# A change to a kernel

A Trainium2 kernel in Tile. Each change is traced through the code before it is run; then its result is given, and at the end why.

## The inputs

From the reference program:

~~~python
kernel_name = 'mk_conv_preact_d2_conv_nchw256_f8a961'
def setup_inputs(seed: int = 0):
    np.random.seed(seed)
    _w = jnp.asarray
    def _rec_inputs():
        import jax
        import jax.numpy as jnp
        _gk = jax.random.key(seed)
        x = -0.0002928 + 1 * jax.random.normal(jax.random.fold_in(_gk, 1), (4, 256, 64, 64), jnp.float32)
        return x
    x = _rec_inputs()
    def _L0_conv_setup():
        import jax, jax.numpy as jnp
        import numpy as np
        from jax import lax
        NUM_HEADS = 8
        HEAD_DIM = 32
        DIM = NUM_HEADS * HEAD_DIM
        SR = 2
        B, H, W = (4, 64, 64)
        key = jax.random.key(seed)
        ks = jax.random.split(key, 6)
        x = jax.random.normal(ks[0], (B, DIM, H, W), dtype=jnp.float32)
        Wq = jax.random.normal(ks[1], (DIM, DIM), dtype=jnp.float32) * (1.0 / np.sqrt(DIM))
        Wk = jax.random.normal(ks[2], (DIM, DIM, SR, SR), dtype=jnp.float32) * (1.0 / np.sqrt(DIM * SR * SR))
        Wv = jax.random.normal(ks[3], (DIM, DIM, SR, SR), dtype=jnp.float32) * (1.0 / np.sqrt(DIM * SR * SR))
        rel_h = jax.random.normal(ks[4], (1, NUM_HEADS, HEAD_DIM, 1, H // SR), dtype=jnp.float32)
        rel_w = jax.random.normal(ks[5], (1, NUM_HEADS, HEAD_DIM, W // SR, 1), dtype=jnp.float32)
        return {'x': x, 'Wq': Wq, 'Wk': Wk, 'Wv': Wv, 'rel_h': rel_h, 'rel_w': rel_w}
    _L0_conv_all = _L0_conv_setup()
    _L0_conv_in = {k: v for k, v in _L0_conv_all.items() if k in ('Wq', 'Wk', 'Wv', 'rel_h', 'rel_w', )}
    del _L0_conv_all
    def _L1_conv_setup():
        import jax, jax.numpy as jnp
        import numpy as np
        from jax import lax
        DIM = 256
        NUM_HEADS = 8
        AREA = 4
        HEAD_DIM = DIM // NUM_HEADS
        def _conv1x1(x, w, b):
            return jnp.einsum('bchw,oc->bohw', x, w) + b[None, :, None, None]
        def _dwconv7(x, w, b):
            y = lax.conv_general_dilated(x, w, window_strides=(1, 1), padding=[(3, 3), (3, 3)], dimension_numbers=('NCHW', 'OIHW', 'NCHW'), feature_group_count=x.shape[1])
            return y + b[None, :, None, None]
        key = jax.random.key(seed)
        ks = jax.random.split(key, 7)
        B, C, H, W = (4, DIM, 64, 64)
        x = jax.random.normal(ks[0], (B, C, H, W), dtype=jnp.float32)
        s = 0.02
        w_qkv = jax.random.normal(ks[1], (3 * C, C), dtype=jnp.float32) * s
        b_qkv = jnp.zeros((3 * C,), dtype=jnp.float32)
        w_pe = jax.random.normal(ks[2], (C, 1, 7, 7), dtype=jnp.float32) * s
        b_pe = jnp.zeros((C,), dtype=jnp.float32)
        w_proj = jax.random.normal(ks[3], (C, C), dtype=jnp.float32) * s
        b_proj = jnp.zeros((C,), dtype=jnp.float32)
        return {'x': x, 'w_qkv': w_qkv, 'b_qkv': b_qkv, 'w_pe': w_pe, 'b_pe': b_pe, 'w_proj': w_proj, 'b_proj': b_proj}
    _L1_conv_all = _L1_conv_setup()
    _L1_conv_in = {k: v for k, v in _L1_conv_all.items() if k in ('w_qkv', 'b_qkv', 'w_pe', 'b_pe', 'w_proj', 'b_proj', )}
    del _L1_conv_all
    return {
        "x": x,
        "L0_conv_Wq": _L0_conv_in["Wq"],
        "L0_conv_Wk": _L0_conv_in["Wk"],
        "L0_conv_Wv": _L0_conv_in["Wv"],
        "L0_conv_rel_h": _L0_conv_in["rel_h"],
        "L0_conv_rel_w": _L0_conv_in["rel_w"],
        "L1_conv_w_qkv": _L1_conv_in["w_qkv"],
        "L1_conv_b_qkv": _L1_conv_in["b_qkv"],
        "L1_conv_w_pe": _L1_conv_in["w_pe"],
        "L1_conv_b_pe": _L1_conv_in["b_pe"],
        "L1_conv_w_proj": _L1_conv_in["w_proj"],
        "L1_conv_b_proj": _L1_conv_in["b_proj"],
    }
~~~

## The kernel

This version passes the check below. Parts that the changes do not touch are left out, as marked.

~~~python
from collections import deque
from contextlib import ExitStack
import concourse.bass as bass
import concourse.tile as tile
from concourse import mybir
from concourse.masks import make_identity
from concourse._compat import with_exitstack
FP = mybir.dt.float32
I32 = mybir.dt.int32
AF = mybir.ActivationFunctionType
ALU = mybir.AluOpType
AX = mybir.AxisListType
# ... lines 13 to 19 left out
RA = HH // NAREA
MK = 1024
NKT = MK // P
# ... lines 23 to 25 left out
HALO = 3
# ... lines 27 to 30 left out
TY, TX, NY, XT, NP, TC = 16, 2, 4, WW // 2 + 4, 88, 8
# ... lines 32 to 39 left out
BLOCKS = [("A", b) for b in range(B)] + [("B", b) for b in range(B)]
UNITS = 2 * NCH
PHASES = -(-2 * len(BLOCKS) * UNITS * NKT // 3)
# ... lines 43 to 60 left out
):
# ... lines 62 to 64 left out
    pool = ctx.enter_context(tc.tile_pool(name="work", bufs=1))
    psum = ctx.enter_context(tc.tile_pool(name="psum", bufs=1, space=bass.MemoryType.PSUM))
# ... lines 67 to 131 left out
        return psum.tile([P, 2, CH], FP, tag=f"s{n}", name=name, bufs=1)
    turn, banks = [0], ["m0", "m1"]
# ... lines 134 to 136 left out
    def ps_side(name):
        if now[0] < 0:
            return ps_pair(name)[:, 0, :]
        return psum.tile([P, CH], FP, tag=banks[1], name=name, bufs=1)
    plan = {}
    def at(g, j, f):
        g, j = g + int(j // NKT), int(j % NKT)
        plan.setdefault((g, j), []).append(f)
    side, quick = deque(), deque()
    now, last = [-1], len(BLOCKS) * UNITS * NKT
    phase = [0]
    upcoming, held = [], []
    def task(parts, f, *args, due, ready=None):
        side.append([parts, f(*args), False, ready, due * NKT])
    def task_at(step, parts, f, *args, due, ready=None, lag=1):
        expected = [step * 2 // 3 + 1 + lag, parts]
        upcoming.append(expected)
        def give():
            upcoming.remove(expected)
            task(parts, f, *args, due=due, ready=ready)
        at(0, step, give)
    def supply():
        far = 24
        comes = [0] * (far + 1)
        chained = 0
        for parts, _, started, ready, _ in side:
            if started or ready is None or ready():
                comes[0] += parts
            elif ready.__name__ == "chained":
                chained += 5
                comes[min(chained, far)] += parts
            else:
                comes[1] += parts
        for when, parts in upcoming:
            if when - phase[0] <= far:
                comes[max(when - phase[0], 1)] += parts
        total, least = 0, 4.0
        for h in range(far):
            total += comes[h]
            least = min(least, total / max(1, (h + 1) * 13 / 16))
        return least
    def choose():
        if not begun():
            able = [n for n, (_, _, _, ready, _) in enumerate(side) if ready is None or ready()]
            if not able:
                return False
            n = min(able, key=lambda n: side[n][4])
            mine = side[n]
            del side[n]
            side.appendleft(mine)
        return True
    def pressure():
        total, most = 0, 0.0
        for parts, _, started, ready, due in sorted(side, key=lambda t: t[4]):
            if started or ready is None or ready():
                total += parts
                most = max(most, total / max((due - now[0]) / 1.5 - 1, 1))
# ... lines 194 to 201 left out
    def need(made, key):
        while key not in made:
            choose()
            advance()
        return made[key]
    def begun():
        return bool(side) and side[0][2]
# ... lines 209 to 212 left out
    def later(token, f, start=0, first=False):
        if now[0] < 0:
            f()
            norm_done[token] = -2
        else:
            norms_left.insert(0 if first else len(norms_left), (token, f, start))
    def norm_next(token=None):
        for n, (of, f, start) in enumerate(norms_left):
            if (of == token) if token else start <= phase[0]:
                del norms_left[n]
                f()
                norm_done[of] = phase[0]
# ... lines 225 to 229 left out
    def normed(*token):
        def ready():
            return (
                token in norm_done and norm_done[token] < phase[0] and not any(of == token for of, _, _ in norms_left)
            )
        return ready
    def soon(f):
        if now[0] < 0:
            f()
        else:
            quick.append(f)
    stats, norms = {}, {}
    def stats_of(key):
        if key not in stats:
            stats[key] = pool.tile([P, CT, NCH, 6], FP, tag="st", name=f"st_{key[0]}{key[1]}", bufs=2)
        return stats[key]
    def keep_busy(n):
        ps = ps_pair("idle")[:, 0, :P]
        for _ in range(n):
            T.matmul(ps, lhsT=idle, rhs=idle, start=True, stop=True)
    def plan_norm(key, g, j):
        name = f"{key[0]}{key[1]}"
        made = {}
        def aggregate():
            for tag, cols in (("mv", 2), ("gmean", 1), ("dev", 1), ("gvar", 1)):
                shape = [P, CT, cols] if cols > 1 else [P, CT]
                made[tag] = pool.tile(shape, FP, tag=tag, name=f"{tag}_{name}", bufs=2)
            mv = made["mv"]
            for t in range(CT):
                V.bn_aggr(out=mv[:, t, :], in_=stats[key][:, t].rearrange("p c s -> p (c s)"))
        def means():
            mv, mean, dev = made["mv"], made["gmean"], made["dev"]
            ps = ps_side(f"gm_{name}")[:, :CT]
            T.matmul(ps, lhsT=gmat, rhs=mv[:, :, 0], start=True, stop=True)
            S.copy(mean, ps)
            V.tensor_sub(dev, mv[:, :, 0], mean)
            V.tensor_mul(dev, dev, dev)
            V.tensor_add(dev, dev, mv[:, :, 1])
        def variances():
            ps = ps_side(f"gv_{name}")[:, :CT]
            T.matmul(ps, lhsT=gmat, rhs=made["dev"], start=True, stop=True)
            S.activation(made["gvar"], ps, AF.Identity, bias=eps)
            norm = pool.tile([P, 2, CT], FP, tag="norm", name=f"norm_{name}", bufs=8)
            shift, rstd = norm[:, 0, :], norm[:, 1, :]
            G.tensor_tensor(rstd, made["gvar"], neghalf, ALU.pow)
            if key == ("A", 0):
                V.scalar_tensor_tensor(shift, made["gmean"], -1.0, rstd, ALU.mult, ALU.mult)
            else:
                G.tensor_tensor(shift, made["gmean"], rstd, ALU.mult)
                G.tensor_scalar(shift, shift, -1.0, None, ALU.mult)
            norms[key] = shift, rstd
        def quietly(f, n):
            f()
            if key == ("A", 0):
                keep_busy(n)
        if key == ("A", 0):
# ... lines 286 to 292 stand in the diff
                advance()
            quick.popleft()()
        shift, rstd = norms[key]
        if by_vector:
            V.tensor_scalar(dst, src, rstd[:, t : t + 1], shift[:, t : t + 1], ALU.mult, ALU.add)
            return
        S.activation(dst, src, AF.Identity, bias=shift[:, t : t + 1], scale=rstd[:, t : t + 1])
    qs, ks, vs, atts, dens, avs = {}, {}, {}, {}, {}, {}
    spare = []
    def k_tile(key):
        return pool.tile([P, 2, MK], FP, tag="k", name="k_" + "_".join(map(str, key)), bufs=2)
    def v_tile(key):
        return pool.tile([P, NKT, C], FP, tag="v", name="v_" + "_".join(map(str, key)), bufs=2)
    HC = CH // 2
    accs, made_p = {}, {}
    in_bank, bank_count = tc.alloc_semaphore("in_bank"), [0]
    def acc_of(g):
        if g not in accs:
            accs[g] = pool.tile([P, 4, CH], FP, tag="acc", name="acc", bufs=2)
        return accs[g]
    def pair_of(h):
        return slice(2 * (h % 2), 2 * (h % 2) + 2)
    def acc_half(g, u):
        return acc_of(g).rearrange("p (l b) (u n) -> p u b l n", l=2, u=2)[:, u]
    def parts_of(f):
        full, half = (3 * f + 1) // 2, (3 * f // 2 + 1, 0) if f % 2 == 0 else (3 * f // 2, 1)
        return (full if full < last else None), (half if half[0] < last else None)
    def score_product(out, s, h, cols):
        g, j = divmod(s, NKT)
        rows, unit = slice(HD * h, HD * h + HD), units[g]
        return [
            T.matmul(
                out[n : n + WIDE], lhsT=unit[2]()[rows, unit[0], j * P + n : j * P + n + WIDE],
                rhs=unit[1]()[rows, cols], start=True, stop=True,
            )
            for n in range(0, P, WIDE)
        ]
    def scores(f):
        full, half = parts_of(f)
        a, b, c = [ps_banks(n, "s") for n in ((0, 1, 2) if f % 2 == 0 else (0, 2, 1))]
        every = slice(0, CH)
        def half_product(h):
            u = half[1]
            return score_product(
                c[:, h // 2, HC * (h % 2) : HC * (h % 2) + HC], half[0], h, slice(HC * u, HC * u + HC)
            )
        if half is not None:
            for h in (1, 3):
                for first in half_product(h):
                    first.then_inc(in_bank, 1)
# ... lines 343 to 352 left out
        def exp_full(n):
            g, j = divmod(full, NKT)
# ... lines 355 to 360 left out
        def exp_half():
            if half is None:
                return
            (g, j), u = divmod(half[0], NKT), half[1]
# ... lines 365 to 371 left out
    def weighted(s, av, u=None):
        g, j = divmod(s, NKT)
        unit, v = units[g], units[g][3]()
        for h in range(4):
# ... lines 376 to 380 left out
            T.matmul(
                out, lhsT=v[:, j, unit[0] * P + HD * h : unit[0] * P + HD * h + HD], rhs=rhs,
                start=(j == 0 and not u), stop=(j == NKT - 1), skip_group_check=True,
            )
    def add_up(s, n):
        g = s // NKT
# ... lines 387 to 399 left out
    def divide(g, unit):
# ... lines 401 to 409 left out
        made = {}
        def reciprocals():
            rb = made["rb"] = pool.tile([P, CH], FP, tag="rb", name="rb", bufs=1)
# ... lines 413 to 418 left out
        def multiply():
            V.tensor_mul(unit[4]()[:, unit[0], :], avs.pop(g), made["rb"])
        at(*((g + 2, 1) if g < len(units) - 2 else (g + 1, 6)), reciprocals)
        at(g + 2, 6 if g < len(units) - 2 else 0, multiply)
# ... lines 423 to 426 left out
    def plan_a(b, u, prep):
# ... lines 428 to 436 left out
        taps, fetched = {}, {}
        def load(a):
            fetched["a", a] = phase[0] if now[0] >= 0 else -4
# ... lines 440 to 487 left out
                vs[key] = v
        for c in range(NCH):
            at(early + c // 2, 4 * (c % 2), lambda c=c: look(c))
            at(early + c // 2, 4 * (c % 2) + (6 if b == 1 else 8 if b else 3), lambda c=c: add_stats(c))
        plan_norm(key, early + (5 if b > 1 else 4), 1 if b != 1 else 4)
        for a in range(NAREA):
            g = prep + (1 + 3.6 * a if b == 1 else 0.05 + 3.7 * a if b else 6 + 2.2 * a)
            at(0, int(NKT * (g - 2.4)), lambda a=a: load(a))
            for n in range(8):
                at(0, (max(int(NKT * (g - 1.9)), 3) if b else int(NKT * (g - 1.6))) + n, lambda a=a, n=n: later(("taps", b, a), lambda: make_taps(a, n), fetched["a", a] + 4))
            for n in range(2):
                if b == 0 and a and n:
                    held.append((4, make_k, a, n))
                else:
                    task_at(int(NKT * (g + 0.6 * n)), 4, make_k, a, n, due=min(g + 3.7, u) if a < 3 or not n else u + 0.3, ready=normed("taps", b, a))
                task_at(
                    int(NKT * (g + 0.6 * n + 1.2)), 4, make_v, a, n, due=min(g + 4.2, u - 0.2), ready=normed("taps", b, a)
                )
        xcs, hqs, made_q = {}, {}, {}
        def fetch(c):
            fetched["q", c] = phase[0] if now[0] >= 0 else -4
            hqs[c] = load_chunk(b, c, "hq")
        def norm_chunk(c, t):
            normalize(key, hqs[c][:, t, :], hqs[c][:, t, :], t)
        def make_q(c, qd):
            settle(("hq", b, c))
            if qd == 0:
                made_q[c] = pool.tile([P, 2, CH], FP, tag="q", name=f"q0_{b}_{c}", bufs=2)
            hq, ps = hqs[c], ps_side(f"q0ps_{b}_{c}_{qd}")
            for t in range(CT):
                product(
                    ps, lhsT=wq0_sb[:, t, qd * P : (qd + 1) * P], rhs=hq[:, t, :], start=(t == 0), stop=(t == CT - 1)
                )
                if t == 0:
                    yield
            S.copy(made_q[c][:, qd, :], ps)
            if qd == 1:
                qs["A", b, c] = made_q.pop(c)
                hqs.pop(c)
        def load_residual(c):
            xcs[c] = load_chunk(b, c, "xc")
        def add_residual(c):
            V.tensor_add(xcs[c], xcs[c], atts["A", b, c])
        def store_chunk(c):
            xc = xcs.pop(c)
            for t in range(CT):
                V.bn_stats(out=stats_of(("B", b))[:, t, c, :], in_=xc[:, t, :])
            nc.sync.dma_start(xmid[b][c], xc)
        for c in range(NCH):
            g = u + 2 * c
# ... lines 538 to 544 stand in the diff
            at(g + 3, 0, lambda c=c: load_residual(c))
            at(g + 4, 1, lambda c=c: add_residual(c))
            at(g + 4, 2, lambda c=c: store_chunk(c))
        return [
            (
                n % 2,
                lambda n=n: need(qs, ("A", b, n // 2))[:, n % 2, :],
                lambda n=n: need(ks, ("A", b, n % 2)),
                lambda: need(vs, key),
                lambda n=n: att_of(("A", b, n // 2)),
            )
            for n in range(UNITS)
# ... lines 557 to 564 stand in the diff
        def norm(a, t):
            normalize(key, hs[a][:, t, :], hs[a][:, t, :], t)
        kvs, vcs = {}, {}
        def make_k(a, qd, half):
            settle(("hs", b, a))
            if qd == 0 and half == 0:
                kvs["k"] = k_tile(("B", b, a))
            k, ps = kvs["k"], ps_side(f"k1ps_{b}_{a}_{qd}_{half}")
            for t in range(CT):
                product(
                    ps, lhsT=wqkv_sb[:, t, 1, qd * P : (qd + 1) * P],
                    rhs=hs[a][:, t, half * CH : (half + 1) * CH], start=(t == 0), stop=(t == CT - 1),
                )
                if t == 0:
                    yield
            S.activation(
                k[:, qd, :].rearrange("p (r f t x) -> p t r f x", r=4, f=TX, t=4)[:, 2 * half : 2 * half + 2],
                ps.rearrange("p (t r x f) -> p t r f x", t=2, r=4, f=TX), AF.Identity, bias=bqkv_sb[:, 1, qd : qd + 1],
            )
            if qd == 1 and half == 1:
                ks["B", b, a] = k
        def load_v(a, n):
            vcs[a, n] = pool.tile([P, 2, 4 * TX, XT], FP, tag="vc", name=f"vc_{b}_{a}_{n}", bufs=4)
            nc.sync.dma_start(vcs[a, n], vala[b][a][:, :, 2 * n : 2 * n + 2].rearrange("t c h f x -> (t c) h f x"))
        def make_v(a, n):
            if n == 0:
                kvs["v"] = v_tile(("B", b, a))
            v, vc = kvs["v"], vcs.pop((a, n))
            V.transpose(
                out=v[:, :, 2 * n * HD : 2 * (n + 1) * HD].rearrange("p j (h x) -> p h j x", h=2),
                in_=vc[:, :, :, 1 : 1 + WW // TX],
            )
            if n == 3:
                vs["B", b, a] = v
        def make_q(c, qd):
            settle(("hs", b, c // 2))
            if qd == 0:
                kvs["q"] = pool.tile([P, 2, CH], FP, tag="q", name=f"q1_{b}_{c}", bufs=2)
            q, ps = kvs["q"], ps_side(f"q1ps_{b}_{c}_{qd}")
            for t in range(CT):
                product(
                    ps, lhsT=wqkv_sb[:, t, 0, qd * P : (qd + 1) * P],
                    rhs=hs[c // 2][:, t, (c % 2) * CH : (c % 2 + 1) * CH],
                    start=(t == 0), stop=(t == CT - 1),
                )
                if t == 0:
                    yield
            S.activation(q[:, qd, :], ps, AF.Identity, bias=bqkv_sb[:, 0, qd : qd + 1])
            if qd == 1:
                qs["B", b, c] = q
        for a in range(NAREA):
# ... lines 616 to 628 stand in the diff
                task_at(
                    NKT * (u + 2 * c - 2) + 1, 2, make_q, c, qd, due=u + 2 * c - 0.5, ready=normed("hs", b, c // 2)
                )
        rest, made_x = {}, {}
        def load_residual(c):
            made_x[c] = chunk_tile(f"xm_{b}_{c}")
            nc.sync.dma_start(made_x[c], xmid[b][c])
        def load_rest(c, t):
            need(convolved, b)
            if t == 0:
                rest[c] = chunk_tile(f"cv_{b}_{c}")
            cv = rest[c]
            for y in range(c * RC, (c + 1) * RC):
                n, r = y // TY, TY - 1 - y % TY
                nc.sync.dma_start(
                    cv[:, t, :].rearrange("p (f r x) -> p r f x", f=TX, r=RC)[:, y - c * RC],
                    conv[b][t * P : (t + 1) * P, r * TX : (r + 1) * TX, n, :],
                )
        def by_column(a):
            return a.rearrange("p (f q) -> p q f", f=TX)
        def add_conv(c, ts=range(CT)):
            cv, att = rest[c], atts["B", b, c]
            for t in ts:
                V.scalar_tensor_tensor(
                    by_column(cv[:, t, :]), by_column(cv[:, t, :]), bpe_sb[:, t : t + 1],
                    att[:, t, :].rearrange("p (q f) -> p q f", f=TX), ALU.add, ALU.add,
                )
        def project(c, to):
            cv, ps = rest[c], ps_side(f"ops_{b}_{c}_{to}")
            for t in range(CT):
                product(
                    ps, lhsT=wp_sb[:, t, to * P : (to + 1) * P], rhs=cv[:, t, :], start=(t == 0), stop=(t == CT - 1)
                )
                if t == 0:
                    yield
            xm = made_x[c]
            x_to = xm[:, to, :].rearrange("p (q f) -> p q f", f=TX)
            V.scalar_tensor_tensor(x_to, by_column(ps), bproj_sb[:, to : to + 1], x_to, ALU.add, ALU.add)
            if to == 1:
                rest.pop(c)
                nc.sync.dma_start(ov[b][:, :, c * CH : (c + 1) * CH], made_x.pop(c))
        def project_last(c):
            cv, xm, ps = rest[c], made_x[c], [ps_pair("ops")[:, 0, :] for _ in range(CT)]
            for t in range(CT):
                if t == CT - 1:
                    divide(len(units) - 1, units[-1])
                    add_conv(c, [t])
                    for n in range(2):
                        V.tensor_reduce(sums[:, n, len(units) - 1 :], spare[n], AX.X, ALU.add)
                for to in range(CT):
                    product(
                        ps[to], lhsT=wp_sb[:, t, to * P : (to + 1) * P], rhs=cv[:, t, :],
                        start=(t == 0), stop=(t == CT - 1),
                    )
            within = pool.tile([P, 2 * len(units)], FP, tag="p", name="within", bufs=PB)
            V.tensor_scalar(within, sums.rearrange("p k g -> p (k g)"), LIMIT, None, ALU.is_le)
            least = pool.tile([P, 1], FP, tag="least", name="least", bufs=1)
            V.tensor_reduce(least, within, AX.X, ALU.min)
            count = ps_pair("count")[0:1, 0, 0:1]
            T.matmul(count, lhsT=least, rhs=ones[:, 0:1], start=True, stop=True)
            for to in range(CT):
                x_to = xm[:, to, :].rearrange("p (q f) -> p q f", f=TX)
                V.scalar_tensor_tensor(x_to, by_column(ps[to]), bproj_sb[:, to : to + 1], x_to, ALU.add, ALU.add)
                nc.sync.dma_start(ov[b][:, to, c * CH : (c + 1) * CH], xm[:, to, :])
                if to == 0:
                    V.tensor_scalar(bad, count, -1.0, float(P), ALU.mult, ALU.add)
        for c in range(NCH):
            g, j = (u + 2 * c + 4, 1) if b < B - 1 or c < NCH - 2 else (u + 2 * c + 3, 7)
            if b == B - 1 and c == NCH - 1:
                for t in range(CT):
                    at(g - 2, 2 + t, lambda c=c, t=t: load_rest(c, t))
                at(g - 2, 4, lambda c=c: load_residual(c))
                at(g - 1, 1, lambda c=c: add_conv(c, [0]))
# ... lines 702 to 708 stand in the diff
                task_at(NKT * g + j + 2, 2, project, c, to, due=g + (2.2 if b < B - 1 else 3), lag=0)
        return [
            (
                n % 2,
                lambda n=n: need(qs, ("B", b, n // 2))[:, n % 2, :],
                lambda n=n: need(ks, ("B", b, n // 4)),
                lambda n=n: need(vs, ("B", b, n // 4)),
                lambda n=n: att_of(("B", b, n // 2)),
            )
            for n in range(UNITS)
        ]
    def plan_zeros(g):
        def zeros():
            width = vals[0][0].rearrange("f c x -> (f c x)").shape[0] // P
            zero = pool.tile([P, max(3 * width, BY * BX * C // P)], FP, tag="rows", name="zero", bufs=2)
            V.memset(zero, 0.0)
            flat = bands.rearrange("k y x c -> (k y x c)").rearrange("(p n) -> p n", p=P)
            nc.sync.dma_start(flat, zero[:, : flat.shape[1]])
            for b in range(B):
                for lo, hi in ((0, HALO), (HALO + HH, HH + 2 * HALO)):
                    nc.sync.dma_start(
                        vals[b][lo:hi].rearrange("r f c x -> (r f c x)").rearrange("(p n) -> p n", p=P),
                        zero[:, : (hi - lo) * width],
                    )
        def taps():
            tap = pool.tile([NTAP, C], FP, tag="cout", name="tap", bufs=2)
            nc.sync.dma_start(tap, wpe.rearrange("c k -> k c"))
            for n in range(7):
                nc.sync.dma_start(
                    bands[:, TY - 1 : TY + 6, TX + 5 - n, :].rearrange("k y c -> y k c"),
                    tap[n : n + 43 : 7, :].rearrange("y (k c) -> y k c", c=TC),
                )
        made = {}
        def matrices(k, dcs):
            if k not in made:
                made[k] = pool.tile([NP, 2, TY, TX * TC], FP, tag="band", name=f"made_{k}", bufs=2)
            band = made[k]
            for dc in dcs:
                p = NP // 2 * (dc // 2 % 2) + dc % 2
                nc.sync.dma_start(
                    band[p : p + 2 * (TY + 6) - 1 : 2, dc // 4],
                    bass.AP(
                        tensor=bands.tensor, offset=bands.offset + (k * BY * BX + TX + 5 - dc) * TC,
                        ap=[[BX * TC, TY + 6], [BX * TC, TY], [1, TX * TC]],
                    ),
                )
            if TX + 5 in dcs:
                nc.sync.dma_start(mats[k], made.pop(k))
        at(g, 0, zeros)
        at(g, 4, taps)
        for k in range(C // TC):
            for n in range(TX + 6):
                at(g + 1, 6 * k + n, lambda k=k, n=n: matrices(k, [n]))
    stored, convolved, written = {}, {}, [-9, -9]
    def plan_values(b, c, start):
        made = {}
        def load():
            made["at"] = phase[0]
            made["h"] = chunk_tile(f"hv_{b}_{c}")
            nc.sync.dma_start(made["h"], xmid[b][c])
        def norm(t):
            normalize(("B", b), made["h"][:, t, :], made["h"][:, t, :], t)
        def values(t):
            vout = pool.tile([P, RC, TX, XT], FP, tag="vout", name=f"vout_{b}_{c}_{t}", bufs=2)
            written.append(phase[0])
            V.memset(vout[:, :, :, 0], 0.0)
            V.memset(vout[:, :, :, 1 + WW // TX :], 0.0)
            settle(("hv", b, c))
            h = made["h"]
            ps = ps_side(f"vals_ps_{b}_{c}_{t}")
            for tt in range(CT):
                product(
                    ps, lhsT=wqkv_sb[:, tt, 2, t * P : (t + 1) * P], rhs=h[:, tt, :],
                    start=(tt == 0), stop=(tt == CT - 1),
                )
                if tt == 0:
                    yield
            S.activation(
                vout[:, :, :, 1 : 1 + WW // TX], ps.rearrange("p (r x f) -> p r f x", r=RC, f=TX), AF.Identity,
                bias=bqkv_sb[:, 2, t : t + 1],
            )
            for n in range(2):
                nc.sync.dma_start(
                    vala[b][c // 2][2 * (c % 2) + n, :, 4 * t : 4 * t + 4].rearrange("c h f x -> h c (f x)"),
                    vout[:, 4 * n : 4 * n + 4].rearrange("p r f x -> p (r f x)"),
                )
            out = vout.rearrange("p r f x -> p r (f x)")
            for f in range(TX):
                at_row = (1 - f) * (XT - 1)
                nc.sync.dma_start(
                    vals[b][HALO + c * RC : HALO + (c + 1) * RC, f, t * P : (t + 1) * P, :].rearrange("r p x -> p r x"),
                    out[:, :, at_row : at_row + XT],
                )
# ... lines 802 to 810 stand in the diff
                ready=lambda: written[-2] + 4 <= phase[0] and normed("hv", b, c)(), lag=1 + 4 * t,
            )
    loaded = {}
    shares = deque((b, k) for b in range(B) for k in range(C // TC))
    def load_share(must):
# ... lines 816 to 821 stand in the diff
            elif (b, c) not in stored:
                return
        shares.popleft()
        row, size = C * XT, TC * XT
        if b and (b * (C // TC) + k) % 3 == 2:
            place = const.tile([P, 2 * CT * 4 * C], FP, tag="wkv", name=f"share_{b}_{k}")
            n = 2 * NY * size
            xs = place[:NP, :n].rearrange("p (h y c x) -> p h y c x", h=2, y=NY, c=TC)
            band = place[:NP, n : n + 2 * TY * TX * TC].rearrange("p (h y m) -> p h y m", h=2, y=TY)
        else:
            band = pool.tile([NP, 2, TY, TX * TC], FP, tag="band", name=f"band_{b}_{k}", bufs=2)
            xs = pool.tile([NP, 2, NY, TC, XT], FP, tag="rows", name=f"rows_{b}_{k}", bufs=2)
        loaded[b, k] = band, xs, phase[0]
        nc.sync.dma_start(band, mats[k])
        for a in range(4):
            p = NP // 2 * (a % 2)
            nc.sync.dma_start(
                xs[p : p + NP // 2, a // 2].rearrange("p y c x -> p y (c x)")[:, :, : size - 3],
                bass.AP(
                    tensor=vals[b].tensor, offset=vals[b].offset + k * size + a,
                    ap=[[row, NP // 2], [TY * TX * row, NY], [1, size - 3]],
                ),
            )
    def convolve(b, n):
        size = NY * WW // TX
        ps = ps_side(f"conv_ps_{b}_{n}")
        for k in range(2):
            band, xs, _ = loaded.pop((b, 2 * n + k))
            for i in range(2):
                for half in range(2):
                    for m in range(4):
                        T.matmul(
                            ps[HD * m : HD * m + HD, (2 * k + i) * size : (2 * k + i + 1) * size].rearrange(
                                "p (y x) -> p y x", y=NY
                            ),
                            lhsT=band[:, half].rearrange("p y (x c) -> p (y x) c", c=TC)[:, :, 4 * i + m],
                            rhs=xs[:, half, :, 4 * i + m, : WW // TX], start=(half == 0), stop=(half == 1),
                        )
            if k == 0:
                load_share(False)
                yield
        out = pool.tile([P, 4, size], FP, tag="cout", name=f"cout_{b}_{n}", bufs=2)
        S.copy(out.rearrange("p i y -> p (i y)"), ps)
        nc.sync.dma_start(
            conv[b][16 * n : 16 * n + 16].rearrange("(i c) m y x -> (c m) i (y x)", i=4), out
        )
        load_share(False)
        if n == C // 16 - 1:
            convolved[b] = True
        yield
    def plan_conv(b, n, start):
        when = int(start * NKT)
        room = 3 if b else 2
        for _ in range(room if n == 0 else 0):
            at(0, when - 8, lambda: len(loaded) < room and load_share(True))
        def chained():
            return all(k in loaded and loaded[k][2] + 6 <= phase[0] for k in ((b, 2 * n), (b, 2 * n + 1)))
        task_at(when, 2, convolve, b, n, due=start + 2.5, ready=chained, lag=5)
# ... lines 880 to 907 left out
    def accumulate(s, u):
        g = s // NKT
        if g not in weights_left:
            av_of[g] = psum.tile([P, CH], FP, tag=banks[0], name="av", bufs=1)
            weights_left[g] = 2 * NKT
        weighted(s, av_of[g], u)
        weights_left[g] -= 2 if u is None else 1
        if weights_left[g] <= 2 * (NKT - 1):
            opened.add(g)
    def evict(g, count=False):
        if weights_left[g] == 0 and g in av_of:
            if count:
                copies[0] += 1
                return
            avs[g] = pool.tile([P, CH], FP, tag="av", name="av_sb", bufs=2)
            S.copy(avs[g], av_of.pop(g))
    def add_ready():
        for _ in range(len(to_add)):
            s, n = to_add.popleft()
            g = s // NKT
            if s % NKT and g not in opened:
                to_add.append((s, n))
                continue
            if s % NKT and s != last - 1:
                add_up(s, n)
            sums_left[g] = sums_left.get(g, 2 * NKT) - 1
            if sums_left[g] == 0:
                to_divide.append(g)
    def side_parts(budget):
        if not side or not choose():
            return 0
        mine, done = side[0], 0
        while done < budget and side and side[0] is mine:
            advance()
            done += 1
        return done
    def boundary(parts):
        return next((n for n in range(1, len(parts)) if parts[n][0] // NKT != parts[0][0] // NKT), 0)
    for parts, g, *args in held:
        task(parts, g, *args, due=0.6)
    f = step = 0
    before, credit = [], 0.0
    while f < PHASES or before or plan or side or quick or norms_left or to_add or to_divide:
        now[0], phase[0] = step, f
        exps = scores(f) if f < PHASES else [lambda: None] * 3
        mine = []
        if f < PHASES:
            full, half = parts_of(f)
            mine = sorted(([half] if half else []) + [(full, None)], key=lambda b: b[0])
        due = bool(to_divide)
        exps[0]()
        add_ready()
        due = bool(to_divide) if f >= PHASES else due
        exps[1]()
        cut = boundary(before)
# ... lines 963 to 974 stand in the diff
            divisors(g, *([last - 1] if g == final else []))
            if g < final:
                divide(g, units[g])
            else:
                rb = pool.tile([P, CH], FP, tag="p", name="rb", bufs=PB)
                V.reciprocal(rb, dens[g])
                spare.extend((dens.pop(g), rb))
# ... lines 982 to 988 stand in the diff
                parts = side_parts(2)
            elif begun() and side[0][0] % 2:
                parts = side_parts(1)
            elif boundary(mine):
                parts = side_parts(2) if wanted >= 0.9 else 0
# ... lines 994 to 1001 stand in the diff
        if f >= PHASES:
            side_parts(2)
        if quick and f >= PHASES:
            quick.popleft()()
        while step < -(-3 * (f + 1) // 2):
            do(*divmod(step, NKT))
            step += 1
        if before:
            evict(before[-1][0] // NKT, True)
        work = max(parts, done_den)
        force = f >= PHASES or f < 20 or pressure()[0] <= 4
        while norms_left and (force or busy(work, 0.75) <= 0.3 + 0.1 * len(norms_left)) and norm_next():
            copies[0] += 1
            force = f >= PHASES
        behind[0], copies[0] = min(busy(work), 0.4), 0
        if before:
            evict(before[-1][0] // NKT)
        before = mine
        to_add.extend((s, n) for s, u in mine for n in ((0, 1) if u is None else (2 + u,)))
        f += 1
class PairUnit:
    def __init__(self, group, qd, s):
        self.group, self.qd, self.s = group, qd, s
@with_exitstack
def general_path(
    ctx: ExitStack,
    tc: tile.TileContext,
    x: bass.AP,
    wq0: bass.AP,
    wk0: bass.AP,
    wv0: bass.AP,
    relh: bass.AP,
    relw: bass.AP,
    wqkv: bass.AP,
    bqkv: bass.AP,
    wpe: bass.AP,
    bpe: bass.AP,
    wproj: bass.AP,
    bproj: bass.AP,
    out: bass.AP,
):
    nc = tc.nc
    V, S, G, T = nc.vector, nc.scalar, nc.gpsimd, nc.tensor
    const = ctx.enter_context(tc.tile_pool(name="gconst", bufs=1))
    pool = ctx.enter_context(tc.tile_pool(name="gwork", bufs=1))
    psum = ctx.enter_context(tc.tile_pool(name="gpsum", bufs=1, space=bass.MemoryType.PSUM))
    xv = x.rearrange("b (t p) n -> b p t n", p=P)
    ov = out.rearrange("b (t p) n -> b p t n", p=P)
    def load_x(b):
        tiles = []
# ... lines 1052 to 1098 left out
        return psum.tile([P, CH], FP, tag="m", name=name, bufs=1)
    def ps_wide(name):
        return psum.tile([P, 2, CH], FP, tag="s", name=name, bufs=3)
# ... lines 1102 to 1147 left out
        tiles = pair_tiles("k", MK, 6, name)
# ... lines 1149 to 1152 left out
    def v_tile(name):
        v = pool.tile([P, NKT, NH // 2, 3, HD], FP, tag="v", name=name, bufs=2)
        for kt in range(NKT):
# ... lines 1156 to 1159 left out
    def spread_heads(tiles, cols, ps, bias):
        for i in range(4):
# ... lines 1162 to 1165 left out
            elif i < 2:
# ... lines 1167 to 1169 left out
    def project_heads(tiles, cols, w, h, hcols, bias, name, wide=False):
# ... lines 1171 to 1211 left out
    def weighted(u, av, kt, p):
        for i in range(2):
            T.matmul(
                av[64 * i : 64 * i + 64, :], lhsT=u.v[:, kt, 2 * u.qd + i, u.s : u.s + 2, :],
                rhs=p[:, i, :], start=(kt == 0), stop=(kt == NKT - 1),
# ... lines 1217 to 1225 left out
    def attend(groups, side):
# ... lines 1227 to 1235 left out
        for ui, u in enumerate(units):
# ... lines 1237 to 1241 left out
            before = None
            for j in range(NKT):
# ... lines 1244 to 1253 left out
                if before is not None:
                    weighted(u, av, j - 1, before)
                before = p
                upto = (len(todo) * (j + 1)) // NKT
# ... lines 1258 to 1260 left out
            weighted(u, av, NKT - 1, before)
# ... lines 1262 to 1264 left out
    def layer0(b, xs):
# ... lines 1266 to 1310 left out
        hs, qs, atts = {}, {}, {}
        def make_h(a):
            hs[a] = normed(xs, mean, rstd, a * RA, (a + 1) * RA, f"0_{a}")
        def make_q(g, wide=False):
            c, qd = g // 2, g % 2
            qs[g] = pair_tiles("q", CH, 4, f"q0_{g}")
            project_heads(
                qs[g], slice(0, CH), wq0_sb[:, :, qd * P : (qd + 1) * P], hs[c // 2],
# ... lines 1319 to 1348 left out
    def layer1(b, xs, st):
        mean, rstd = group_stats(st, f"1")
        hs, qs, ks, vs, atts, pads, accs = {}, {}, {}, {}, {}, {}, {}
        def rows_of(a):
            return max(0, a * RA - HALO), min(HH, (a + 1) * RA + HALO)
        def make_h(a):
            hs[a] = normed(xs, mean, rstd, *rows_of(a), f"1_{a}")
# ... lines 1356 to 1358 left out
        def make_q(g, wide=False):
            a, half, qd = g // 4, g // 2 % 2, g % 2
            qs[g] = pair_tiles("q", CH, 4, f"q1_{g}")
            project_heads(
                qs[g], slice(0, CH), wqkv_sb[:, :, 0, qd * P : (qd + 1) * P], hs[a],
                own(a, half * CH, CH), bqkv_sb[:, 0, qd : qd + 1], f"q1ps_{g}", wide,
            )
        def make_k(a, qd, half, wide=False):
            if half == 0:
                ks[a, qd] = k_tiles(f"k1_{a}_{qd}")
            project_heads(
                ks[a, qd], slice(half * CH, (half + 1) * CH), wqkv_sb[:, :, 1, qd * P : (qd + 1) * P],
                hs[a], own(a, half * CH, CH), bqkv_sb[:, 1, qd : qd + 1],
                f"k1ps_{a}_{qd}_{half}", wide,
            )
        def make_v(a, m, wide=False):
# ... lines 1375 to 1377 left out
            for n in range(2):
                for t in range(CT):
                    T.matmul(
                        ps[:, n * C : (n + 1) * C], lhsT=hs[a][:, t, own(a, (2 * m + n) * P, P)],
# ... lines 1382 to 1388 left out
        def make_pad(a, t):
# ... lines 1390 to 1393 left out
            for lo in range(r0, r1, 8):
# ... lines 1395 to 1397 left out
                for tt in range(CT):
                    T.matmul(
                        ps[:, :n], lhsT=wqkv_sb[:, tt, 2, t * P : (t + 1) * P],
                        rhs=hs[a][:, tt, (lo - r0) * WW : (hi - r0) * WW],
                        start=(tt == 0), stop=(tt == CT - 1),
                    )
                at = lo - (a * RA - HALO)
                S.activation(
                    pad[:, at : at + hi - lo, HALO : HALO + WW],
# ... lines 1407 to 1530 left out
~~~

## The check

Each version is built for the chip and then run in the instruction-level simulator with its race detector on. The run must end, and the outputs must be finite and agree with the reference within bounds. A version can fail by a data race, a semaphore race, a deadlock, NaN or inf, wrong values, a read of memory that it has not written, or a refusal by the build. The simulator fills memory that was never written with NaN and refuses most reads of bytes that still belong to an earlier tile. Tile gives a tile its slot at its first write; tiles of one tag take their slots in the order in which the code first writes them, while other ready work may be reordered; a deadlock over slots is found when the kernel is built.

## Change 1, to the kernel above

~~~diff
--- before.py
+++ after.py
@@ -286,7 +286,7 @@
             at(g - 1, 0, lambda: keep_busy(44))
         at(g, j, aggregate)
         at(g, j + 1, lambda: soon(lambda: quietly(means, 4)))
-        at(g, j + 3, lambda: soon(lambda: quietly(variances, 10)))
+        at(g, j + (6 if g >= 0 else 3), lambda: soon(lambda: quietly(variances, 10)))
     def normalize(key, dst, src, t, by_vector=False):
         while key not in norms:
             while begun():
@@ -538,7 +538,7 @@
             at(g - 3, 4, lambda c=c: fetch(c))
             for t in range(CT):
                 at(g - 2, 1 + 2 * t, lambda c=c, t=t: later(
-                    ("hq", b, c), lambda: norm_chunk(c, t), fetched["q", c] + 4, True
+                    ("hq", b, c), lambda: norm_chunk(c, t), fetched["q", c] + 5, True
                 ))
             for qd in range(2):
                 task_at(NKT * (g - 2) + 4, 2, make_q, c, qd, due=g - 0.3, ready=normed("hq", b, c))
@@ -557,8 +557,9 @@
         ]
     def plan_b(b, u):
         key = ("B", b)
-        hs = {}
+        hs, since = {}, {}
         def load(a):
+            since[a] = phase[0]
             hs[a] = pool.tile([P, CT, TA], FP, tag="h", name=f"h1_{b}_{a}", bufs=3)
             for half in range(2):
                 nc.sync.dma_start(hs[a][:, :, half * CH : (half + 1) * CH], xmid[b][2 * a + half])
@@ -616,13 +617,13 @@
             g = u + 4 * a
             at(g - 6, 3, lambda a=a: load(a))
             for t in range(CT):
-                at(g - 5, 2 + 3 * t, lambda a=a, t=t: later(("hs", b, a), lambda: norm(a, t), 0, True))
+                at(g - 5, 2 + 3 * t, lambda a=a, t=t: later(("hs", b, a), lambda: norm(a, t), since[a] + 6, True))
             for n in range(4):
                 task_at(
                     NKT * (g - 4) + 1 + 4 * n, 2, make_k, a, n // 2, n % 2, due=g - 0.4, ready=normed("hs", b, a)
                 )
             for n in range(4):
-                at(g - 3, 1 + 2 * n, lambda a=a, n=n: load_v(a, n))
+                at(g - 4, 3 + 2 * n, lambda a=a, n=n: load_v(a, n))
                 at(g - 2, 1 + 2 * n, lambda a=a, n=n: make_v(a, n))
         for c in range(NCH):
             for qd in range(2):
@@ -702,7 +703,7 @@
                 at(g - 1, 3, lambda c=c: project_last(c))
                 continue
             for t in range(CT):
-                at(g - 2, 7 + 4 * t, lambda c=c, t=t: load_rest(c, t))
+                at(g - 2, 5 + 3 * t, lambda c=c, t=t: load_rest(c, t))
             at(g - 1, 6, lambda c=c: load_residual(c))
             at(g, j, lambda c=c: add_conv(c))
             for to in range(CT):
@@ -802,9 +803,9 @@
             if t == CT - 1:
                 stored[b, c] = True
         when = int(start * NKT)
-        at(0, when - 3, load)
+        at(0, when - 5, load)
         for t in range(CT):
-            at(0, when + 5 + t, lambda t=t: later(("hv", b, c), lambda: norm(t), made["at"] + 4, True))
+            at(0, when + 5 + t, lambda t=t: later(("hv", b, c), lambda: norm(t), made["at"] + 6, True))
         for t in range(CT):
             task_at(
                 when + 7, 2, values, t, due=start + 4,
@@ -816,6 +817,8 @@
         if not shares:
             return
         b, k = shares[0]
+        if must and len(loaded) >= (3 if b else 2):
+            return
         for c in range(NCH):
             if must:
                 need(stored, (b, c))
@@ -963,12 +966,19 @@
         for s, u in before[:cut]:
             accumulate(s, u)
         if cut:
-            evict(before[0][0] // NKT)
             copies[0] += 1
-        exps[2]()
         _, rate = pressure()
         parts = done_den = 0
-        if due and not begun():
+        wanted = credit + max(min(supply(), 2.0), min(rate, 2.0))
+        bare = cut and not begun() and not due and f < PHASES and rate <= 1.5 and (wanted < 0.8 or not choose())
+        if cut and not bare:
+            evict(before[0][0] // NKT)
+        exps[2]()
+        if bare:
+            evict(before[0][0] // NKT)
+            banks.reverse()
+            credit = min(wanted, 0.5)
+        elif due and not begun():
             done_den = 1
             copies[0] += 1
             g = to_divide.popleft()
@@ -982,7 +992,6 @@
         elif quick and not begun() and not cut and f < PHASES:
             quick.popleft()()
         else:
-            wanted = credit + max(min(supply(), 2.0), min(rate, 2.0))
             if rate > 2:
                 parts = side_parts(4)
             elif rate > 1.5 or due or f >= PHASES or wanted >= (0.8 if cut else 1.5):
@@ -994,8 +1003,6 @@
             elif wanted >= 0.5 and not cut or begun():
                 parts = side_parts(1)
             credit = max(-0.5, min(wanted - parts, 0.5))
-            if cut and not parts and not begun():
-                banks.reverse()
         for s, u in before[cut:]:
             accumulate(s, u)
         add_ready()
~~~

### Trace

1. The diff in order.
   - `plan_norm`: `variances` is queued at `j + 6` for `g >= 0` (`ps_side`, tags "gvar" and "norm").
   - `hq` norm: start becomes fetch + 5.
   - `plan_b`: a dict `since` records the phase of `load(a)`, and the `hs` norm start goes from 0 to `since[a] + 6` (tag "h", 3 slots).
   - `load_v`: `(g-3, 1+2n)` becomes `(g-4, 3+2n)` (tag "vc", 4 slots, DRAM `vala`).
   - `load_rest`: steps 7, 11 become 5, 8 (chunk tile, DRAM `conv`).
   - `plan_values`: load at `when - 5`, norm at `made["at"] + 6` (chunk tile).
   - `load_share`: returns when `must` and enough shares are loaded (tags "band", "rows").
   - Main loop: `wanted` is computed earlier, a `bare` case is new, and `evict` and `banks.reverse()` move (PSUM tags m0, m1).

2. Where do cuts occur? `parts_of` gives f=4: full 6, half (7,0); f=5: full 8, half (7,1); f=10: full 15, half (16,0); f=16: full 24, half (25,0).
   - When `before` is f=5's list, `[(7,1),(8,None)]`, cut = 1. From f=10, `[(15,None),(16,0)]`, cut = 1.
   - Step 23 ends in f=15's list `[(22,1),(23,None)]`, so there is no cut and the closing `evict(before[-1][0] // NKT)` copies the bank.
   - At a cut `accumulate` has brought `weights_left[g]` to 0: 16 less 2 for each full step and 1 for each half. So `evict` does copy in either branch.

3. Can the reversal put the new `av` on a bank with an open side product? A side generator keeps its `ps_side` tile across `yield`.
   - `bare` demands `not begun()`, and `begun` is `side[0][2]`.
   - Its `choose()` only moves an entry to the front and starts nothing.
   - When `bare` holds, no `side_parts`, `quick` or divisor branch runs in that chain.
   - After `banks.reverse()`, `accumulate(before[cut:])` calls `psum.tile(tag=banks[0])`, the former side bank. Its last side tile has its evacuation earlier in program order, so the new tile waits on that release.
   - If `weighted` then calls `need(vs, ...)` and advances a side task, that task takes the other bank, whose old `av` is read by `S.copy` in the `evict` already emitted.
   - Order on both tags is therefore writer, reader, next writer.

4. In the non-bare cut, the copy comes before `exps[2]()` and the bank is not swapped. The new `av` has the same tag as the old one and waits for the copy. That costs time only.

5. Are the accumulate bits right after a swap? `start=(j == 0 and not u)`: for step 16, u=0 comes in f=10 and u=1 in f=11. The Trainium skill's PSUM page says that a first matmul clears the bits of the whole bank in the quadrants it writes, and that a later one without the flag overwrites where bits are clear. Head h writes its own quadrant if the unprinted `out` follows `HD * h`; those lines are left out and unchanged. The previous side product's bits are cleared by u=0 either way.

6. Is `supply()` safe when it is evaluated every phase? It calls `ready` functions that only read `norm_done`, `loaded` and `written`. `wanted` is bound before every branch, including the `boundary(mine)` one. In the due and quick branches `credit` is unchanged, as before. `exps[2]` now follows `pressure()`; the printed parts of `scores` add no side task, while the exp bodies are left out.

7. `variances` at `j + 6`: for `j = 4`, `at(g, 10)` becomes `(g+1, 2)` through the divmod in `at`. The suspicion is that `normalize` meets `key not in norms` with an empty `quick`, and `popleft` raises.
   - For A with b > 1, aggregate is at `(early+5, 1)` and variances at `(early+5, 7)`.
   - The consumers are at `int(NKT*(g-1.9))` with `g = prep + 0.05`, or after the later fetches. `early` is computed in left-out lines, as is the B call of `plan_norm`.
   - The shift is 3 steps, about 2 phases. For `hs` the new start (+6) moves the t=0 consumer later too.
   - It stays open, with nothing printed that makes it fail.

8. `since[a]`: `load` runs at `(g-6, 3)` and the lambda that reads it at `(g-5, 2+3t)`, 7 and 10 steps later. The key exists. From step 3 to the t=0 call is about 4.7 phases, so start = +6 delays the norm by one or two phases. `make_k` and `make_q` carry `ready=normed("hs", ...)`, which needs `norm_done[token] < phase[0]` and no remaining entry, so the raw tile is not taken by an ordinary choice. A forced `need` reaches `settle(("hs", b, a))` first; its body is left out.

9. `load_v` six steps earlier: does it read `vala` before `values` writes it? There is no `need(stored, ...)` here, so program order must supply the write.
   - For area a, the loads are at steps 3, 5, 7, 9 counted from `g-4`, with `g = u + 4a`; the first area starts at `u-4`.
   - `load_rest(0)` calls `need(convolved, b)` at about `u+2`, and `convolved` follows 16 `convolve` tasks, each over shares. A forced share load calls `need(stored, (b, c))` for every c.
   - So all values of b must be stored many groups before `u+2` unless the convolution is badly late. The starts are in left-out lines.
   - Slots: area a's four `make_v` end at step `NKT*(g-2)+7`, and area a+1's loads begin at `NKT*g+3`. Four slots suffice.

10. `load_share` guard: with the head share of batch 0 and two loaded it returns; with batch 1 it returns at three. The caller already tests `len(loaded) < room`, so only a batch-1 call with a batch-0 head changes, and that avoids a third "band" tile over two slots. Refills after each `loaded.pop` use `load_share(False)`, which the guard ignores. With two loaded: pop to 1, load to 2, pop, load. `chained` stays attainable.

11. Chunk tiles live longer: `hv` is allocated 2 steps earlier; `cv` comes 2 and 3 steps earlier. `residual` and `xm` loads do not move. If the slots of the chunk tag were exactly filled, a DMA on the sync queue could wait for a reader that waits behind it. The tag and slot count of `chunk_tile` are left out, so no count can be formed. `cv` for c is freed at `project`, and the `cv` of c+1 mostly starts two groups after that of c; the shift is under half a group.

12. Weighing: the bank swap is closed by `not begun()` together with `evict` emitted before `banks.reverse()`. The riskiest new access is `load_v`'s earlier read of `vala`, closed indirectly by `need(convolved, b)` at `load_rest` and `need(stored, (b, c))`. The remaining risks, chunk slots (a build deadlock) and an empty `quick`, rest on unprinted lines. The forecast is a pass, with a slot deadlock as the main alternative.

Verdict before the run: it passes the check (chance of passing: 73 in 100).

### Result

The version passed the check. It also gave the right result on a Trainium2 chip.

## Why change 1 passed

A near version deadlocked:

~~~text
DeadlockException: Deadlock detected!
Tile band_0_30_17077 (needed by I-17079, InstDMACopy from kernel.py::836) is waiting for a slot of tag 'band' of pool 'work' (bufs=2); all of that tag's slots are held by band_0_28_17034, band_0_29_17060.
Tile vout_2_0_0_17345 (needed by I-17346, InstMemset from kernel.py::775) is waiting for a slot of tag 'vout' of pool 'work' (bufs=2); all of that tag's slots are held by vout_1_7_0_17113, vout_1_7_1_17168.
Tile conv_ps_0_14_17400 (needed by I-17401, InstMatmult from kernel.py::854) is waiting for a slot of tag 'm0' of pool 'psum' (bufs=1); all of that tag's slots are held by vals_ps_2_0_0_17348.
[cut]
~~~

From that version to this one:

~~~diff
--- before.py
+++ after.py
@@ -818,4 +818,6 @@
             return
         b, k = shares[0]
+        if must and len(loaded) >= (3 if b else 2):
+            return
         for c in range(NCH):
             if must:
~~~

The easiest place to break is the prefetch of convolution shares. In `plan_conv` the test `len(loaded) < room` uses the room of the batch being planned, `room = 3 if b else 2`, but `load_share` takes whatever `shares[0]` is. A call for a later batch can therefore meet a batch 0 head. Batch 0 shares never take the `wkv` place (`if b and ...`), so all of them need tag `band`, with `bufs=2`. For heads of later batches, one of any three consecutive shares goes to `wkv`, so three fit.

`if must and len(loaded) >= (3 if b else 2): return` takes the limit from the head's own batch.

The near version differs by that test alone. Its message names `band_0_30` waiting while `band_0_28` and `band_0_29` hold both slots. Only `convolve` of `conv_ps_0_14` pops them. That tile waits for `m0`, held by `vals_ps_2_0_0`, whose `values` waits for a `vout` slot held by `vout_1_7_0` and `vout_1_7_1`. Their stores use `nc.sync`, likely behind the blocked `I-17079`, since both tiles bear higher numbers; the message is cut before that link. The call with room 3 is likely the one from batch 1. The slot count comes from the code, and the cycle from the message except for that last link.

The trace in hindsight. Step 10 decided it: it saw the room mismatch and the third `band` tile over two slots.

Step 12 is false in "closed indirectly by `need(convolved, b)` at `load_rest`", and in step 9 "So all values of b must be stored many groups before `u+2`" does not follow: `load_rest` for c = 0 is planned at (u+2, 5), after the first area's `load_v` at (u-4, 3), so it cannot force the earlier write, and `need(stored, ...)` runs only under `must`.

Step 6 is false in "only read `norm_done`, `loaded` and `written`": `normed` also reads `norms_left` and `phase`.

Steps 5, 6, 7, 8, 9 and 11 rested partly on left-out lines. The pass settles, for the checked run, the doubts about an empty `quick`, the chunk slots and the earlier `load_v`.

To carry over. When a prefetch guard is computed for one batch but the loader takes the head of a shared queue, check that the limit matches the slots which the head item's own batch can use.
